# A change to a kernel

A Trainium2 kernel in raw Bass. Each change is traced through the code before it is run; then its result is given, and at the end why.

## The inputs

From the reference program:

~~~python
kernel_name = 'mk_vit_tower_d2_tok_img1024_r4_b76f5e'
~~~

The reference program's inputs, by name, type and shape:

~~~text
x: float32 [64, 3, 96, 96]
L0_tok_W_lin: float32 [256, 768]
L0_tok_b_lin: float32 [256]
L0_tok_class_token: float32 [1, 1, 256]
L0_tok_position_embeddings: float32 [1, 37, 256]
L0_attn_W_up: float32 [256, 256]
L0_attn_b_up: float32 [256]
L0_attn_conv_w: float32 [128, 3]
L0_attn_conv_b: float32 [128]
L0_attn_W_delta: float32 [128, 128]
L0_attn_b_delta: float32 [128]
L0_attn_W_B: float32 [128, 64]
L0_attn_b_B: float32 [64]
L0_attn_W_C: float32 [128, 64]
L0_attn_b_C: float32 [64]
L0_attn_A_log: float32 [128, 64]
L0_attn_D_skip: float32 [128]
L0_attn_W_down: float32 [128, 256]
L0_attn_b_down: float32 [256]
L0_ffn_gate_weight: float32 [8, 256]
L0_ffn_gate_bias: float32 [8]
L0_ffn_up_weights: float32 [8, 128, 256]
L0_ffn_down_weights: float32 [8, 256, 128]
L0_ffn_shared_up_weight: float32 [512, 256]
L0_ffn_shared_down_weight: float32 [256, 512]
L1_attn_W_dq: float32 [256, 64]
L1_attn_W_uq: float32 [64, 256]
L1_attn_W_dkv: float32 [256, 64]
L1_attn_W_uk: float32 [64, 256]
L1_attn_W_uv: float32 [64, 256]
L1_attn_W_o: float32 [256, 256]
L1_ffn_Wr: float32 [256, 8]
L1_ffn_br: float32 [8]
L1_ffn_W1: float32 [8, 256, 512]
L1_ffn_b1: float32 [8, 512]
L1_ffn_W2: float32 [8, 512, 256]
L1_ffn_b2: float32 [8, 256]
~~~

## The kernel

This version passes the check below. Parts that the changes do not touch are left out, as marked.

~~~python
from contextlib import ExitStack
import concourse.bass as bass
from concourse import mybir
P = 128
NI, L = 64, 37
NP = L - 1
T = NI * L
IC = 8
CH = IC * L
NCH = NI // IC
D, HALVES = 256, 2
FK = 6
# ... lines 13 to 50 left out
ds = bass.ds
# ... lines 52 to 56 left out
         ("before", P), ("not_first", E8 * TT), ("tile_ends", TT), ("one8", E8), ("slot_tile", ST),
# ... lines 58 to 78 left out
def build(nc, small, dense, patches, w_lin, a_rows, up0, dn0, w1, w2, b1, b2, gates_dram, slots,
          rows_dram, delta_dram, h_dram, gate_dram, out):
    with ExitStack() as ctx:
        def sb(name, shape, dt=F32):
            return ctx.enter_context(nc.sbuf_tensor(name, shape, dt))
        def sem(name):
            return ctx.enter_context(nc.semaphore(name))
        RING = SLOTS * STEP
        REST = 16608
        mem = sb("mem", [P, RING + REST])
        AREA = 30720
        def at(off, words, dt=F32):
            v = mem[:, off:off + words]
            return v if dt == F32 else v.bitcast(dt)
        def home(off, words, dt=F32):
            assert off + words <= REST
            return at(RING + off, words, dt)
        hT = home(0, HALVES * T).rearrange("p (a i l) -> p a i l", a=HALVES, i=NI)
        hF = hT.rearrange("p a i l -> p a (i l)")
        hT0 = at(16704, HALVES * T).rearrange("p (a i l) -> p a i l", a=HALVES, i=NI)
        hF0 = hT0.rearrange("p a i l -> p a (i l)")
        xn = home(4736, HALVES * TP).rearrange("p (a t) -> p a t", a=HALVES)
        gflat = home(9600, 2 * E8 * CH)
# ... lines 102 to 107 stand in the diff
        posb = sb("posb", [P, HALVES, L])
        lg = sb("lg", [P, TT, E8])
        sc = sb("sc", [P, TT, E8])
        rt1 = sb("rt1", [P, TT, E8])
        rt2 = sb("rt2", [P, TT, E8])
        rt2b = sb("rt2b", [P, TT, E8])
        pairs = sb("pairs", [P, TT, 2, 6])
        gsum = sb("gsum", [P, TT, 2])
        gsel = sb("gsel", [P, TT, 2])
        red = sb("red", [P, TT])
        area = mem[:, 0:AREA]
        a_off = [0]
        def carve(words, dt=F32):
            v = area[:, a_off[0]:a_off[0] + words]
            a_off[0] += words
            assert a_off[0] <= AREA, a_off[0]
            return v if dt == F32 else v.bitcast(dt)
# ... lines 125 to 146 left out
        a_stat = home(0, 4096, BF16).rearrange("p (g e n) -> p g e n", g=P // 8, e=4)
        delta_in = [home(4096 + n * 1024, 1024, BF16).rearrange("p (g t) -> p g t", g=P // 8) for n in range(2)]
        dx_in = [home(6144 + n * 1280, 1024, BF16).rearrange("p (m x n) -> p m x n", m=GROUPS, x=4)
                 for n in range(INJ)]
        b_in = [home(6144 + n * 1280 + 1024, 256, BF16).rearrange("p (m n) -> p m n", m=GROUPS)
                for n in range(INJ)]
        yF = home(9984, T)
        y3 = yF.rearrange("p (i l) -> p i l", i=NI)
        c_win = home(12352, SLOTS * 256)
        c_win4 = c_win.rearrange("p (s j w) -> p s j w", s=2 * SLOTS, j=4)
        c_all = home(14400, PAIRS * L).rearrange("p (q l) -> p q l", q=PAIRS)
        y_rows = [home(15584 + n * 512, 512) for n in range(2)]
# ... lines 159 to 210 left out
        ps = ctx.enter_context(nc.psum_tensor("ps", [P, 8, 512], F32))
        def S(name):
            o, w = AT[name]
            return sm[:, o:o + w]
        def W(name):
            o, w = WAT[name]
            return wd[:, o:o + w]
        ident = S("ident")
        w_up = W("w_up").rearrange("p (k n) -> p k n", k=2)
        gate_w = W("gate_w").rearrange("p (k n) -> p k n", k=2)
        w_r = W("w_r").rearrange("p (k n) -> p k n", k=2)
        w_dqkv = W("w_dqkv").rearrange("p (k n) -> p k n", k=2)
        w_u = W("w_u")
        w_o = W("w_o").rearrange("p (k n) -> p k n", k=2)
        small_in, dense_in, patches_first = sem("small_in"), sem("dense_in"), sem("patches_first")
        lin_in = [sem("lin_in0"), sem("lin_in1")]
        patches_in = [sem("patches_in0"), sem("patches_in1")]
        ffn0_in, ffn1_in = sem("ffn0_in"), sem("ffn1_in")
# ... lines 229 to 235 stand in the diff
        zc_ps, z_copied, c_copied = sem("zc_ps"), sem("z_copied"), sem("c_copied")
        soft_step, delta_ready, dx_ready = sem("soft_step"), sem("delta_ready"), sem("dx_ready")
        right_ready, soft_abs = sem("right_ready"), sem("soft_abs")
        a_in, a_exp, a_step, a_ready = sem("a_in"), sem("a_exp"), sem("a_step"), sem("a_ready")
        b_ps, b_biased, b_split = sem("b_ps"), sem("b_biased"), sem("b_split")
        dx_ps, piece_copied, piece_cut = sem("dx_ps"), sem("piece_copied"), sem("piece_cut")
        h_out, gate_out, kept_back = sem("h_out"), sem("gate_out"), sem("kept_back")
        zeros_set = sem("zeros_set")
        delta_out, factors_out = sem("delta_out"), sem("factors_out")
        delta_loaded = [sem("delta_loaded0"), sem("delta_loaded1")]
        inject_in = [sem(f"inject_in{n}") for n in range(INJ)]
        decay_ps, decayed = sem("decay_ps"), sem("decayed")
        injected, multed, added = sem("injected"), sem("multed"), sem("added")
        window, read_ps = sem("window"), sem("read_ps")
        y_evicted, y_turned, y_copied = sem("y_evicted"), sem("y_turned"), sem("y_copied")
        y_added, y_gated = sem("y_added"), sem("y_gated")
        down_ps, scan_h = sem("down_ps"), sem("scan_h")
# ... lines 253 to 281 left out
        wo_ps, attn_h = sem("wo_ps"), sem("attn_h")
# ... lines 283 to 293 left out
                    step(NCH - 2 + cj, cj, p, False, cj == 0)
            last()
        def ahead(c, cj, p, d):
            return (c, cj, p + d) if p + d < 4 else (c + 1, 1 - cj, p + d - 4)
        def tile(i, u):
            return i * 4 + (u + 2), u % 2, (u + 2) % 4
        def half(i, u):
            return i * 2 + (u + 2) // 2
        def quarter(i, u):
            return i + (u + 2) // 4
        def slot_tiles(eng, step):
            for u in range(-2, 4):
                step(0, u)
            with eng.Fori(1, ST // 4 - 1) as i:
                for u in range(4):
                    step(i, u)
            for u in range(4):
# ... lines 311 to 329 stand in the diff
            nc.scalar.activation(sq[:, j, :, :], xn[:, :, ds(c * CH, CH)],
                                 ACT.Square).then_inc(LN["squared"], 1)
        def act_rstd(act, s, c, j, bank):
            act.wait_ge(LN["var"], LN_FROM[s] + c + 1)
            act.wait_ge(LN["normed"], LN_FROM[s] + c + 1)
            nc.scalar.activation(rstd[:, j, :], ps[:, bank, 0:CH], ACT.Ln,
                                 bias=S("eps")).then_inc(LN["logvar"], 1)
            act.wait_ge(LN["logvar"], LN_FROM[s] + c + 3)
            nc.scalar.activation(rstd[:, j, :], rstd[:, j, :], ACT.Exp,
                                 scale=-0.5).then_inc(LN["rstd"], 1)
        def dve_center(dve, s, c, bank):
            h = hF0 if s == "scan" else hF
            dve.wait_ge(LN["mean"], LN_FROM[s] + c + 1)
# ... lines 343 to 348 stand in the diff
            nc.vector.tensor_tensor(xn[:, :, ds(c * CH, CH)], xn[:, :, ds(c * CH, CH)],
                                    bc(rstd[:, j, :], 1, HALVES),
                                    ALU.mult).then_inc(LN["normed"], 1)
        def staged(eng, step, lag):
            first = lag + lag % 2
            for k in range(first):
                step(k, k % 2, lambda d: k >= d)
            with eng.Fori(first // 2, NCH // 2) as i:
                for j in range(2):
                    step(i * 2 + j, j, lambda d: True)
            for k in range(NCH, NCH + lag):
                step(k, k % 2, lambda d: k - d < NCH)
        def logit_cols(c):
            return ds(c * CH, CH + (TP - T if isinstance(c, int) and c == NCH - 1 else 0))
        def pe_logits(pe, s, ln, c, bank, w):
            cols = logit_cols(c)
            n = CH + (TP - T if isinstance(c, int) and c == NCH - 1 else 0)
            pe.wait_ge(LN["normed"], LN_FROM[ln] + c + 3)
            if not (isinstance(c, int) and c == 0):
                pe.wait_ge(s["logits_copied"], c)
            for k in range(HALVES):
                mm = nc.tensor.matmul(ps[0:E8, bank, 0:n], w[:, k, :], xn[:, k, cols],
                                      start=(k == 0), stop=(k == HALVES - 1))
            mm.then_inc(s["logits"], 1)
        def act_logits(act, s, c, bank):
            cols = logit_cols(c)
            n = CH + (TP - T if isinstance(c, int) and c == NCH - 1 else 0)
            act.wait_ge(s["logits"], c + 1)
            nc.scalar.activation(cwT[:, cols], ps[0:E8, bank, 0:n],
# ... lines 378 to 404 left out
        def piece(c, j, nt):
            if isinstance(c, int) and c < 2:
# ... lines 407 to 409 left out
        def pieces(c, nt):
            return E8 if isinstance(c, int) and c < 2 else nt
        def pe_up(w, row0, cols, bank):
            for k in range(HALVES):
                mm = nc.tensor.matmul(ps[:, bank, 0:CH], w[:, k, row0:row0 + P], xn[:, k, cols],
                                      start=(k == 0), stop=(k == HALVES - 1))
            return mm
        def pe_shared(pe, s, up_w, dn_w):
            for g in range(2 * 4 + 2):
                if g < 8:
                    if g >= 3:
                        pe.wait_ge(s["shared_relu"], g - 2)
                    pe_up(up_w, (E8 + g % 4) * P, ds(g // 4 * CH, CH),
                          5 + g % 3).then_inc(s["shared_up"], 1)
                if g >= 2:
                    g -= 2
                    pe.wait_ge(s["shared_hid"], g + 1)
                    for m in range(HALVES):
                        nc.tensor.matmul(ps[:, 1 + 2 * (g // 4) + m, 0:CH],
                                         dn_w[:, E8 + g % 4, m * P:(m + 1) * P], hid2[:, g % 3, :],
                                         start=(g % 4 == 0), stop=False, skip_group_check=True)
        def act_shared(act, s):
            for g in range(8):
                act.wait_ge(s["shared_up"], g + 1)
                nc.scalar.activation(hid[:, g % 3, :], ps[:, 5 + g % 3, 0:CH],
                                     ACT.Relu).then_inc(s["shared_relu"], 1)
                act.wait_ge(s["shared_relu"], g + 1)
                nc.scalar.activation(hid2[:, g % 3, :], hid[:, g % 3, :],
                                     ACT.Square).then_inc(s["shared_hid"], 1)
        def pe_moe(pe, s, ln, nt, up_w, dn_w):
# ... lines 440 to 446 stand in the diff
                if not on(0):
                    return
                n = pieces(c, nt)
# ... lines 450 to 456 stand in the diff
                        pe.wait_ge(s["relu"], g + 1)
                        pe_up(up_w, j * P, ds(c * CH, CH), 5 + b).then_inc(s["up"], 1)
                    if j == 0:
                        pe.wait_ge(s["h"], c + 1)
                    if j >= 2:
                        g, b = piece(c, j - 2, nt)
                        pe.wait_ge(s["hid"], g + 4)
                        for m in range(HALVES):
                            mm = nc.tensor.matmul(ps[:, 1 + 2 * cj + m, 0:CH],
                                                  dn_w[:, j - 2, m * P:(m + 1) * P], hid2[:, b, :],
                                                  start=(j == 2 and n == nt), stop=(j == n + 1),
                                                  skip_group_check=True)
                mm.then_inc(s["down"], 1)
            staged(pe, step, 1)
            return norm_mean
        def act_exp(act, ready, done, sign):
            act.wait_ge(ready, 1)
# ... lines 474 to 478 left out
                    return
                n = pieces(c, nt)
                for j in range(n):
                    g, b = piece(c, j, nt)
                    act.wait_ge(s["up"], g + 1)
                    act.wait_ge(s["hid"], g + 1)
                    nc.scalar.activation(hid[:, b, :], ps[:, 5 + b, 0:CH],
                                         ACT.Relu).then_inc(s["relu"], 1)
                    if on(1) and j == 6:
                        act_square(act, ln, c - 1, 1 - cj)
                if on(1):
                    act_rstd(act, ln, c - 1, 1 - cj, 0)
            staged(act, step, 1)
        def dve_moe(dve, s, ln, nt):
            dve.sem_inc(s["hid"], 3)
            dve.sem_inc(s["h"], 2)
# ... lines 495 to 500 stand in the diff
                start = isinstance(c, int) and c == 0
                if start:
                    dve.wait_ge(s["gates_first"], 16)
                else:
                    dve.wait_ge(gates_in, (c - cj) * 8 + 16)
                for j in range(pieces(c, nt)):
                    if start and j == EF:
                        dve.wait_ge(gates_in, 16)
                    g, b = piece(c, j, nt)
                    dve.wait_ge(s["relu"], g + 4)
                    a = hid[:, b, :]
                    if j < E8:
                        nc.vector.tensor_tensor(hid3[:, b, :], a, gbc[:, cj, j, :],
                                                ALU.mult).then_inc(s["gate1"], 1)
                        dve.wait_ge(s["gate1"], c * E8 + j + 1)
                        factor = hid3[:, b, :]
                    else:
                        factor = a
# ... lines 519 to 530 stand in the diff
                sp.dma_start(gbc[:, cj, experts, :],
                             gates_dram[experts, ds(c * CH, CH)].partition_broadcast(P)
                             ).then_inc(done or s["gates_in0" if cj == 0 else "gates_in1"], 16)
            sp.wait_ge(s["cwT_first"], 1)
            sp.dma_start(gates_dram[:, 0:512], cwT[:, 0:512]).then_inc(s["gates_out"], 16)
            sp.wait_ge(s["gates_out"], 16)
            load_gates(0, 0, slice(0, EF), s["gates_first"])
            load_gates(0, 0, slice(EF, E8))
            sp.wait_ge(s["cwT"], 4)
            sp.dma_start(gates_dram[:, 512:T], cwT[:, 512:T]).then_inc(s["gates_out"], 16)
            sp.wait_ge(s["gates_out"], 32)
            load_gates(1, 1)
            with sp.Fori(1, NCH // 2) as i:
                for cj in range(2):
                    c = i * 2 + cj
                    sp.wait_ge(s["h"], c + 1)
                    load_gates(c, cj)
# ... lines 548 to 571 left out
        def _(sp):
# ... lines 573 to 577 left out
            def load_patches(c, j):
                if not isinstance(c, int):
                    sp.wait_ge(embedded, c * 2 + 2)
                sp.dma_start(xin[:, j, :, :], patches[ds(c, 1), :, :, :].rearrange(
# ... lines 582 to 591 left out
            sp.wait_ge(embedded, 4 + 2 * NCH)
            sp.dma_start(h_dram, hF0).then_inc(h_out, 16)
# ... lines 594 to 662 left out
            sp.dma_start(hF, h_dram).then_inc(kept_back, 16)
# ... lines 664 to 674 left out
            sp.wait_ge(scan_h, NCH + 2)
# ... lines 676 to 678 left out
            sp.wait_ge(attn_h, NCH)
# ... lines 680 to 684 left out
            def load_rows(i, u, first=False):
# ... lines 686 to 688 left out
                sp.dma_start(slot_row[r], slots[ds(s * P, P), :]).then_inc(slots_in[r], 16)
# ... lines 690 to 697 left out
        def _(pool):
            nc.gpsimd.memset(ones[:], 1.0 / D).then_inc(consts_set, 1)
# ... lines 700 to 719 left out
            nc.gpsimd.tensor_tensor(a_term, a_part[0], a_part[1], ALU.add).then_inc(a_step, 1)
            pool.wait_ge(a_step, 9)
            nc.gpsimd.tensor_tensor(a_term, a_term, a_part[2], ALU.add).then_inc(a_step, 1)
# ... lines 723 to 732 left out
            pool.wait_ge(LN["normed"], LN_FROM["scan"] + NCH + 2)
# ... lines 734 to 797 left out
        def _(pe):
            ln = "scan"
            def pe_embed(k, j, on):
# ... lines 801 to 803 left out
                            pe.wait_ge(lin_in[0], 16)
                            pe.wait_ge(patches_first, 16)
                        if start and f == FK // 2:
                            pe.wait_ge(lin_in[1], 16)
                            pe.wait_ge(patches_in[0], 16)
                        mm = nc.tensor.matmul(ps[:, 2 * j + m, 0:IC * NP],
                                              wl[:, f, m * P:(m + 1) * P], xin[:, j, f, :],
                                              start=(f == 0), stop=(f == FK - 1))
                    return mm
                if on(0):
                    start = isinstance(k, int) and k == 0
                    if not start:
                        pe.wait_ge(patches_in[j], (k - j) * 8 + 16)
                    if not isinstance(k, int):
                        pe.wait_ge(embedded, k * 2 + 2)
                    products(0, start)
                if isinstance(k, int) and k == 1:
# ... lines 821 to 827 stand in the diff
                if on(2):
                    c = k - 2
                    pe.wait_ge(dense_in, 16)
                    pe.wait_ge(LN["normed"], LN_FROM[ln] + c + 3)
                    pe.wait_ge(up_right, c + 1)
                    for m in range(2):
                        for f in range(HALVES):
                            mm = nc.tensor.matmul(ps[:, 6 + m, 0:CH], w_up[:, f, m * P:(m + 1) * P],
                                                  xn[:, f, ds(c * CH, CH)],
                                                  start=(f == 0), stop=(f == 1))
                    mm.then_inc(up_ps, 1)
                if on(1):
                    pe_var(pe, ln, k - 1, 1 - j, 5)
            staged(pe, pe_embed, 2)
            pe.wait_ge(embedded, 4 + 2 * NCH)
            w_b, w_c = W("w_bc")[:, 0:N], W("w_bc")[:, N:2 * N]
            for c in range(NCH):
# ... lines 845 to 854 left out
            pe.wait_ge(LN["normed"], LN_FROM["scan"] + NCH + 2)
# ... lines 856 to 932 left out
                    if t < L:
                        for b, k in quads_made(t, m):
                            if k == 0:
                                pe.wait_ge(delta_loaded[b % 2], 16 * (b // 2 + 1))
                            make_quad(b, k)
            turn_y(NYB - 1)
            ln = "moe0"
            def pe_down(k, j, on):
                if on(0):
                    pe.wait_ge(scan_h, k + 1)
                    pe.wait_ge(y_gated, k + 1)
                    if isinstance(k, int) and k == 0:
                        pe.wait_ge(kept_back, 16 * 4)
                    for m in range(2):
                        mm = nc.tensor.matmul(ps[:, 2 + 2 * j + m, 0:CH],
                                              W("w_down")[:, m * P:(m + 1) * P],
# ... lines 949 to 955 stand in the diff
                if on(3):
                    pe_logits(pe, MOE["moe0"], ln, k - 3, 1, gate_w)
            pe.wait_ge(zeros_set, 5)
            staged(pe, pe_down, 3)
            pe_turn_logits(pe, MOE["moe0"])
            pe.wait_ge(ffn0_in, 32)
            pe_shared(pe, MOE["moe0"], up0s, dn0s)
            pe_turn_weights(pe, MOE["moe0"], 1, rt1)
            last_mean = pe_moe(pe, MOE["moe0"], "attn", 12, up0s, dn0s)
            before_ln = "attn"
            pe.sem_inc(scores_ps, 2)
            pe.sem_inc(p_turned, 2)
            pe.sem_inc(o_ps, 2)
            pe.sem_inc(o_turned, 2)
            pe.sem_inc(wo_ps, 2)
            def compress(c):
                if isinstance(c, int) and c in (1, 2):
                    pe.wait_ge(k_copied, c)
                elif not isinstance(c, int) or c > 2:
                    pe.wait_ge(attn_h, c - 2)
                if not isinstance(c, int) or c > 3:
                    pe.wait_ge(MOE["moe1"]["logits_copied"], c - 3)
                pe.wait_ge(LN["normed"], LN_FROM[before_ln] + c + 3)
                for k in range(HALVES):
                    mm = nc.tensor.matmul(ps[:, 6, 0:CH], w_dqkv[:, k, :], xn[:, k, ds(c * CH, CH)],
                                          start=(k == 0), stop=(k == 1))
                mm.then_inc(cc_ps, 1)
            def queries(c):
                pe.wait_ge(cc_copied, c + 1)
                if not (isinstance(c, int) and c < 3):
                    pe.wait_ge(LN["logvar"], LN_FROM[ln] + c)
# ... lines 987 to 996 left out
            def scores(c, cj, p):
                k = c * 4 + p
                if isinstance(k, int) and k == 0:
                    pe.wait_ge(LN["logvar"], LN_FROM[before_ln] + NCH + 2)
# ... lines 1001 to 1039 left out
            def pe_step(c, cj, p, more2, more1):
# ... lines 1041 to 1055 left out
                    values(*ahead(c, cj, p, 1))
                pe.wait_ge(p_copied, k + 2)
                pe.wait_ge(v_spread, k + 2)
                pe.wait_ge(o_copied, k + 1)
                for im in range(2):
                    nq = 64 if im == 0 else L
                    for ab in range(2 * KG):
                        mm = nc.tensor.matmul(ps[64 * im:64 * im + nq, 5, ab * VB:(ab + 1) * VB],
                                              probT[0:KG * L, ab // KG, ab % KG, 64 * im:64 * im + nq],
                                              vm[p % 2][0:KG * L, im, ab, :], start=True, stop=True)
                mm.then_inc(o_ps, 1)
                if more1 or p < 2:
                    scores(*ahead(c, cj, p, 2))
                if p == 1 and not (isinstance(c, int) and c == 0):
                    if more1:
                        pe.wait_ge(k_copied, c + 2)
                    else:
# ... lines 1073 to 1079 stand in the diff
                if p == 3 and not (isinstance(c, int) and c == 0):
                    pe_var(pe, ln, c - 1, 1 - cj, 7)
                pe.wait_ge(o_scaled, k + 1)
                for a in range(2):
                    mm = nc.tensor.transpose(ps[:, 5, O_T + a * QR:O_T + (a + 1) * QR],
                                             osb[p % 2][0:QR, a, :, :].rearrange("p h d -> p (h d)"),
                                             ident[0:QR, 0:QR])
                mm.then_inc(o_turned, 1)
                if more2 and p == 3:
                    compress(c + 2)
            def pe_last():
# ... lines 1091 to 1097 stand in the diff
                pe_logits(pe, MOE["moe1"], ln, NCH - 1, 6, w_r)
            ln = "moe1"
            attention(pe, pe_first, pe_step, pe_last)
            pe_turn_logits(pe, MOE["moe1"])
            def turn_rows(t):
                n = min(P, T - t * P)
                if t >= 2:
                    pe.wait_ge(rows_copied, t - 1)
                for k in range(HALVES):
                    nc.tensor.transpose(ps[0:n, 3 + t % 2, k * P:(k + 1) * P],
                                        hF[:, k, t * P:t * P + n], ident)
                for k in range(HALVES):
                    mm = nc.tensor.transpose(ps[0:n, 3 + t % 2, D + k * P:D + (k + 1) * P],
                                             xn[:, k, t * P:t * P + n], ident)
                mm.then_inc(rows_ps, 1)
            for t in range(4):
                turn_rows(t)
            pe.wait_ge(chosen, 1)
            onehot = rt1[:].rearrange("p t e -> p (t e)")
            nc.tensor.matmul(ps[:, 1, 0:TT * E8], S("before"), onehot, start=True, stop=True)
            nc.tensor.matmul(ps[:, 2, 0:TT * E8], ones[:], onehot, start=True,
# ... lines 1119 to 1129 left out
            def expert_of(s):
                return pe.value_load(expert_i[0:1, ds(s, 1)], min_val=0, max_val=E8 - 1)
            def hidden(s, j, e):
                pe.wait_ge(x_copied, s + 3)
                pe.wait_ge(hid_biased, s + 1)
                for k in range(2):
                    mm = nc.tensor.matmul(ps[:, 2 + j, 0:HID1], slot_xT[j][:, k, :],
                                          w1s[:, k, ds(e * HID1, HID1)], start=(k == 0), stop=(k == 1))
# ... lines 1138 to 1145 left out
            def outputs(s, j, e):
                pe.wait_ge(hid_copied, s + 3)
                pe.wait_ge(y_biased, s + 1)
                for k in range(4):
                    mm = nc.tensor.matmul(ps[:, 6 + j, 0:D], hid_rT[j][:, k, :],
                                          w2s[:, ds(e * 4 + k, 1), :].rearrange("p o d -> p (o d)"),
# ... lines 1152 to 1154 left out
            def pe_tile(i, u, last=False):
                s, j, r = tile(i, u)
                first = isinstance(i, int) and i == 0 and u == -2
# ... lines 1158 to 1179 left out
        def _(act):
            act.wait_ge(small_in, 16)
            ln = "scan"
            nc.scalar.preload_act_table_set("natural_log_exp_and_others")
            act.sem_inc(LN["logvar"], 2)
# ... lines 1185 to 1188 left out
            def act_embed(k, j, on):
                if on(1):
                    act_square(act, ln, k - 1, 1 - j)
                if on(2):
                    c = k - 2
                    act.wait_ge(up_ps, c + 1)
                    nc.scalar.activation(leftp[:, ds(c * IC, IC), 2:L + 2],
                                         ps[:, 6, 0:CH].rearrange("p (i l) -> p i l", i=IC),
                                         ACT.Identity, bias=S("b_up")[:, 0:1]).then_inc(up_left, 1)
                    nc.scalar.activation(sright[:, ds(c * CH, CH)], ps[:, 7, 0:CH], ACT.Identity,
# ... lines 1199 to 1203 left out
            def act_silu(k, j, on):
# ... lines 1205 to 1208 left out
                if on(1):
                    c = k - 1
                    act.wait_ge(zc_ps, c + 1)
                    nc.scalar.activation(dz[:, ds(c * CH, CH)], ps[:, 1 - j, 0:CH], ACT.Identity,
# ... lines 1213 to 1218 left out
                if on(0):
                    nc.scalar.activation(sright[:, ds(k * CH, CH)], sright[:, ds(k * CH, CH)],
# ... lines 1221 to 1224 left out
            act.wait_ge(LN["normed"], LN_FROM["scan"] + NCH + 2)
# ... lines 1226 to 1335 left out
            def act_step(c, cj, p, more2, more1):
# ... lines 1337 to 1355 left out
                if p == 3 and not (isinstance(c, int) and c == 0):
                    act_rstd(act, ln, c - 1, 1 - cj, 7)
                if p == 2 and not (isinstance(c, int) and c == 0):
                    act_square(act, ln, c - 1, 1 - cj)
                if p == 2 and not (isinstance(c, int) and c < 2):
# ... lines 1361 to 1407 left out
        def _(dve):
# ... lines 1409 to 1415 left out
            for m in range(HALVES):
                pos = S("pos").rearrange("p (a l) -> p a l", a=2)[:, m, :]
                nc.vector.tensor_scalar(posb[:, m, 1:L], pos[:, 1:L], S("b_lin")[:, m:m + 1], None,
                                        ALU.add).then_inc(pos_ready, 1)
                nc.vector.tensor_tensor(posb[:, m, 0:1], pos[:, 0:1], S("cls")[:, m:m + 1],
                                        ALU.add).then_inc(pos_ready, 1)
            dve.wait_ge(pos_ready, 4)
            for m in range(HALVES):
                nc.vector.tensor_copy(hT0[:, m, :, 0], posb[:, m, 0:1].broadcast_to([P, NI])
                                      ).then_inc(pos_ready, 1)
            dve.sem_inc(embedded, 4)
            ln = "scan"
            dve.sem_inc(LN["centered"], 2)
            dve.sem_inc(LN["normed"], 2)
            w = S("conv_w")
            def dve_embed(k, j, on):
                if on(1):
                    dve_center(dve, ln, k - 1, 4)
                if on(0):
                    dve.wait_ge(embedded_ps, k + 1)
                    for m in range(HALVES):
# ... lines 1437 to 1443 stand in the diff
                    images = ds(c * IC, IC)
                    dve.wait_ge(up_left, c + 1)
                    nc.vector.tensor_scalar(cv[:, images, :], leftp[:, images, 0:L], w[:, 0:1],
                                            S("conv_b"), ALU.mult, ALU.add).then_inc(conv_step, 1)
                    for s_ in (1, 2):
                        dve.wait_ge(conv_step, c * 3 + s_)
                        nc.vector.scalar_tensor_tensor(out=cv[:, images, :], in0=leftp[:, images, s_:L + s_],
                                                       scalar=w[:, s_:s_ + 1], in1=cv[:, images, :],
                                                       op0=ALU.mult, op1=ALU.add).then_inc(conv_step, 1)
            staged(dve, dve_embed, 2)
            for q in range(NQ):
                qs = slice(q * QT, (q + 1) * QT)
                dve.wait_ge(z_copied, (q + 1) * NCH // NQ + 2)
                nc.vector.scalar_tensor_tensor(out=delta[:, qs], in0=dz[:, qs], scalar=-1.0,
                                               in1=dz[:, qs], op0=ALU.mult,
                                               op1=ALU.min).then_inc(soft_abs, 1)
            dve.wait_ge(x_ready, NCH)
            for k in range(3):
                n = min(8, THALF - 8 * k)
                dve.wait_ge(b_ps, k + 1)
                for i in range(2):
                    got = ps[:, 4 + k, 0:n * N].rearrange("p (t n) -> p t n", t=n)
                    rest = b_rest[:, 8 * k:8 * k + n, i * N:(i + 1) * N]
                    nc.vector.scalar_tensor_tensor(out=rest, in0=got, scalar=S("own_half")[:, i:i + 1],
                                                   in1=bc(S("b_b")[:, i * N:(i + 1) * N], 1, n),
                                                   op0=ALU.mult, op1=ALU.add).then_inc(b_biased, 1)
            for q in range(NQ):
                qs = slice(q * QT, (q + 1) * QT)
                dve.wait_ge(soft_step, 2 * q + 2)
                nc.vector.scalar_tensor_tensor(out=delta[:, qs], in0=dz[:, qs], scalar=0.0,
                                               in1=delta[:, qs], op0=ALU.max,
                                               op1=ALU.add).then_inc(delta_ready, 1)
# ... lines 1476 to 1506 left out
            def add_injected(t, m):
# ... lines 1508 to 1513 left out
                else:
                    dve.wait_ge(multed, u - GROUPS + 1)
                    nc.vector.tensor_tensor(now, now, got, ALU.add).then_inc(added, 1)
            for u in range(GROUPS * L):
                v = u + 1
                if GROUPS <= v < GROUPS * L:
                    decay_state(v // GROUPS, v % GROUPS)
                add_injected(u // GROUPS, u % GROUPS)
            dve.wait_ge(kept_back, 16 * 4)
            dve.wait_ge(y_copied, NYB)
            for c in range(NCH):
                cs = slice(c * CH, (c + 1) * CH)
                y = images(yF, c * IC, IC)
                nc.vector.scalar_tensor_tensor(out=y, in0=paired(xs1, c * IC, IC), scalar=S("d_skip"),
                                               in1=y, op0=ALU.mult, op1=ALU.add).then_inc(y_added, 1)
                dve.wait_ge(y_added, c + 1)
                nc.vector.tensor_tensor(gated[:, cs], yF[:, cs], sright1[:, cs],
                                        ALU.mult).then_inc(y_gated, 1)
# ... lines 1532 to 1537 stand in the diff
                    for m in range(2):
                        mm = nc.vector.scalar_tensor_tensor(
                            out=hF[:, m, cs], in0=ps[:, 2 + 2 * j + m, 0:CH],
                            scalar=S("b_down")[:, m:m + 1], in1=hF[:, m, cs], op0=ALU.add, op1=ALU.add)
# ... lines 1542 to 1547 stand in the diff
            s = MOE["moe0"]
            dve.wait_ge(s["logits_turned"], 1)
            lgp = ps[:, 0, 0:TT * E8].rearrange("p (t e) -> p t e", t=TT)
            nc.vector.tensor_copy(lg[:], lgp).then_inc(s["lg"], 1)
            dve.wait_ge(s["exp"], 1)
            link(nc.vector.tensor_scalar(sc[:], sc[:], 1.0, None, ALU.add))
            link(nc.vector.reciprocal(sc[:], sc[:]))
            link(nc.vector.tensor_tensor(rt2[:], sc[:], bc(S("gate_b"), 1, TT), ALU.add))
            g4 = rt2[:].rearrange("p t (g e) -> p t g e", g=2)
            link(nc.vector.tensor_tensor(pairs[:, :, :, 0:3], g4[:, :, :, 0:3], g4[:, :, :, 1:4], ALU.add))
            link(nc.vector.tensor_tensor(pairs[:, :, :, 3:5], g4[:, :, :, 0:2], g4[:, :, :, 2:4], ALU.add))
            link(nc.vector.tensor_tensor(pairs[:, :, :, 5:6], g4[:, :, :, 0:1], g4[:, :, :, 3:4], ALU.add))
            link(nc.vector.tensor_reduce(gsum[:], pairs[:], AX, ALU.max))
            link(nc.vector.tensor_tensor(gsel[:, :, 0:1], gsum[:, :, 0:1], gsum[:, :, 1:2], ALU.is_ge))
            link(nc.vector.tensor_scalar(gsel[:, :, 1:2], gsel[:, :, 0:1], -1.0, 1.0, ALU.mult, ALU.add))
            link(nc.vector.tensor_tensor(g4, g4, bc(gsel[:], 3, 4), ALU.mult))
            dve_first_max(link, rt2[:], lg[:], rt1[:])
            link(nc.vector.scalar_tensor_tensor(out=rt2[:], in0=rt1[:], scalar=-1e30, in1=rt2[:],
                                                op0=ALU.mult, op1=ALU.add))
            dve_first_max(link, rt2[:], lg[:], rt2b[:])
            link(nc.vector.tensor_tensor(rt1[:], rt1[:], rt2b[:], ALU.add))
            link(nc.vector.tensor_tensor(rt1[:], rt1[:], sc[:], ALU.mult))
            link(nc.vector.tensor_reduce(red[:], rt1[:], AX, ALU.add))
            link(nc.vector.tensor_scalar(red[:], red[:], 1e-20, None, ALU.add))
# ... lines 1572 to 1584 left out
            def soften(c, cj, p):
# ... lines 1586 to 1589 left out
                nc.vector.tensor_tensor(pr.rearrange("p (a h) l -> p a h l", a=2),
                                        ps[0:QR, 0:2, 0:8 * L].rearrange("p a (h l) -> p a h l", h=8),
                                        bc(bc(S("causal")[0:QR], 1, 8), 1, 2),
                                        ALU.add).then_inc(masked, 1)
# ... lines 1594 to 1610 left out
            def scale_outputs(c, cj, p):
                k = c * 4 + p
                dve.wait_ge(o_ps, k + 3)
                o = ps[0:QR, 5, 0:2 * KG * VB].rearrange("p (x d) -> p x d", x=2 * KG)
                nc.vector.reciprocal(rows[0:QR], o[:, :, KG * DK:VB]).then_inc(inverted, 1)
                dve.wait_ge(inverted, k + 1)
                dve.wait_ge(o_turned, k + 1)
                o = o[:, :, 0:KG * DK].rearrange("p (a b) (h d) -> p a b h d", a=2, h=KG)
                inv = rows[0:QR].rearrange("p (a b) h -> p a b h", a=2)
                for b in range(KG):
                    h0 = min(KG * b, 8 - KG)
                    skip = KG * b - h0
                    ins = nc.vector.tensor_tensor(osb[p % 2][0:QR, :, KG * b:h0 + KG, :],
                                                  o[:, :, b, skip:KG, :],
                                                  bc(inv[:, :, b, skip:KG], 3, DK), ALU.mult)
                ins.then_inc(o_scaled, 1)
            def add_projected(c):
# ... lines 1628 to 1637 stand in the diff
                if more1 or p < 3:
                    spread_values(*ahead(c, cj, p, 1))
                if p == 1 and not (isinstance(c, int) and c == 0):
                    add_projected(c - 1)
                if p == 2 and not (isinstance(c, int) and c == 0):
                    dve_center(dve, ln, c - 1, 7)
                if p == 0 and not (isinstance(c, int) and c < 2):
                    dve_scale(dve, ln, c - 2, cj)
            def dve_last():
# ... lines 1647 to 1652 stand in the diff
            dve.wait_ge(MOE["moe1"]["logits_turned"], 1)
            link(nc.vector.tensor_tensor(lg[:], lgp, bc(S("b_r"), 1, TT), ALU.add))
            dve_first_max(link, lg[:], rt2[:], rt1[:])
            nc.vector.tensor_tensor(rt1[:], rt1[:], bc(S("real"), 2, E8), ALU.mult).then_inc(chosen, 1)
            link(nc.vector.tensor_reduce(red[:], lg[:], AX, ALU.max))
            nc.vector.tensor_tensor(lg[:], lg[:], bc(red[:], 2, E8), ALU.subtract).then_inc(lg1, 1)
            dve.wait_ge(exp1, 1)
            link(nc.vector.tensor_reduce(red[:], sc[:], AX, ALU.add))
            link(nc.vector.reciprocal(red[:], red[:]))
            link(nc.vector.tensor_tensor(sc[:], sc[:], bc(red[:], 2, E8), ALU.mult))
            dve.wait_ge(chosen, 1)
            link(nc.vector.tensor_tensor(rt2[:], rt1[:], sc[:], ALU.mult))
            link(nc.vector.tensor_reduce(gate[:], rt2[:], AX, ALU.add))
            dve.wait_ge(counted, 1)
            totF, runF = tot[:].rearrange("p e t -> p (e t)"), run[:].rearrange("p e t -> p (e t)")
            link(nc.vector.tensor_scalar(tot[:], ps[:, 2, 0:TT * E8].rearrange("p (t e) -> p e t", t=TT),
                                         float(D), None, ALU.mult))
            link(nc.vector.tensor_tensor_scan(runF, S("not_first"), totF, 0.0, ALU.mult, ALU.add))
# ... lines 1671 to 1673 left out
            link(nc.vector.tensor_reduce(ntile[:, 0, :], full, AX, ALU.add))
            link(nc.vector.tensor_tensor_scan(ntile[:, 1, :], S("one8"), ntile[:, 0, :], 0.0, ALU.mult,
                                              ALU.add))
# ... lines 1677 to 1679 left out
            link(nc.vector.tensor_tensor(run[:], run[:], bc(ntile[:, 2, :], 2, TT), ALU.add))
            link(nc.vector.tensor_tensor(rt2[:], run[:].rearrange("p e t -> p t e"),
                                         ps[:, 1, 0:TT * E8].rearrange("p (t e) -> p t e", t=TT), ALU.add))
            link(nc.vector.tensor_tensor(rt2[:], rt2[:], rt1[:], ALU.mult))
            link(nc.vector.tensor_reduce(slot_f[:], rt2[:], AX, ALU.add))
# ... lines 1685 to 1693 left out
            link(nc.vector.tensor_reduce(spare2, owner, AX, ALU.add))
# ... lines 1695 to 1706 left out
            def bias_hidden(s, j):
                e = dve.value_load(expert_i[0:1, ds(s, 1)], min_val=0, max_val=E8 - 1)
                dve.wait_ge(hid_ps, s + 3)
                dve.wait_ge(hid_relu, s + 1)
                nc.vector.tensor_tensor(hid_b[j], ps[:, 2 + j, :], b1r[:, ds(e * HID1, HID1)],
                                        ALU.add).then_inc(hid_biased, 1)
            def finish_rows(i, u):
                s, j, r = tile(i, u)
                e = dve.value_load(expert_i[0:1, ds(s, 1)], min_val=0, max_val=E8 - 1)
                dve.wait_ge(y_ps, s + 3)
                if not (isinstance(i, int) and half(i, u) == 0):
                    dve.wait_ge(y_out[j], half(i, u) * 16)
                nc.vector.tensor_tensor(out_row[j], ps[:, 6 + j, 0:D], b2r[:, ds(e * D, D)],
                                        ALU.add).then_inc(y_biased, 1)
                nc.vector.tensor_copy(slot_token[:, ds(s, 1)],
                                      slot_row[r][:, ROW - 1:ROW].bitcast(I32))
                dve.wait_ge(y_biased, s + 3)
                nc.vector.scalar_tensor_tensor(out=out_row[j], in0=out_row[j],
                                               scalar=slot_row[r][:, 2 * D:2 * D + 1],
                                               in1=slot_row[r][:, 0:D], op0=ALU.mult,
                                               op1=ALU.add).then_inc(y_ready, 1)
            def dve_tile(i, u, last=False):
                s, j, r = tile(i, u)
                bias_hidden(s, j)
                if not (isinstance(i, int) and i == 0 and u == -2):
# ... lines 1732 to 1734 left out
def kernel(**inputs):
# ... lines 1736 to 1760 left out
    pieces = {
# ... lines 1762 to 1781 left out
        "one8": every(np.ones(E8)), "slot_tile": every(np.arange(ST)),
# ... lines 1783 to 1816 left out
    h_dram = nc.dram_tensor("h_kept", (P, HALVES, T), F32, kind="Internal").ap()
# ... lines 1818 to 1822 left out
~~~

## The check

Each version is built for the chip and then run in the instruction-level simulator with its race detector on. The run must end, and the outputs must be finite and agree with the reference within bounds. A version can fail by a data race, a semaphore race, a deadlock, NaN or inf, wrong values, a read of memory that it has not written, or a refusal by the build. The simulator fills memory that was never written with NaN and refuses most reads of bytes that still belong to an earlier tile. The race detector takes semaphore waits and drains, with what follows from them, as order. Queue order serves between TensorE's matmuls and transposes, except in the row-tile case below; on another engine it does not order a compute instruction's write after an earlier compute instruction's read, whatever the distance. It also counts as data races, when nothing orders them, two engines on one PSUM bank and 32-partition quadrant, reads included; two matmuls from different row tiles of one tiling mode into one bank and quadrant; and two Pool instructions in which different Q7 cores both read or both write the same 16 partitions, the cores being counted from each operand's start partition. A wait on an engine's compute instruction covers its earlier compute instructions. Most reads of SBUF or PSUM bytes last written under another tensor's name are refused, padding included.

## Change 1, to the kernel above

~~~diff
--- before.py
+++ after.py
@@ -102,6 +102,7 @@
         gbc = gflat.rearrange("p (a e t) -> p a e t", a=2, e=E8)
         sq = home(14336, 2 * HALVES * CH).rearrange("p (j k t) -> p j k t", j=2, k=HALVES)
         rstd = home(15520, 2 * CH).rearrange("p (j t) -> p j t", j=2)
+        hsum = home(16112, CH)
         wd = at(29952, NDENSE)
         sm = sb("sm", [P, NSMALL])
         ones = sb("ones", [P, P])
@@ -229,7 +230,7 @@
         consts_set = sem("consts_set")
         pos_ready = sem("pos_ready")
         embedded_ps, embedded = sem("embedded_ps"), sem("embedded")
-        LN = {n: sem(f"ln_{n}") for n in ("mean", "centered", "squared", "var", "logvar", "rstd", "normed")}
+        LN = {n: sem(f"ln_{n}") for n in ("summed", "mean", "centered", "squared", "folded", "var", "logvar", "rstd", "normed")}
         LN_FROM = {"scan": 0, "moe0": NCH, "attn": 2 * NCH, "moe1": 3 * NCH}
         up_ps, up_left, up_right = sem("up_ps"), sem("up_left"), sem("up_right")
         conv_step, x_ready = sem("conv_step"), sem("x_ready")
@@ -311,19 +312,14 @@
                 step(ST // 4 - 1, u, last=(u == 3))
         block = ctx.enter_context(nc.Block())
         def pe_mean(pe, s, c, bank, deep=1):
-            h = hF0 if s == "scan" else hF
+            pe.wait_ge(LN["summed"], LN_FROM[s] + c + 1)
             pe.wait_ge(LN["centered"], LN_FROM[s] + c + 3 - deep)
-            for k in range(HALVES):
-                mm = nc.tensor.matmul(ps[:, bank, 0:CH], ones[:], h[:, k, ds(c * CH, CH)],
-                                      start=(k == 0), stop=(k == HALVES - 1))
-            mm.then_inc(LN["mean"], 1)
+            nc.tensor.matmul(ps[:, bank, 0:CH], ones[:], hsum, start=True, stop=True).then_inc(LN["mean"], 1)
         def pe_var(pe, s, c, j, bank, deep=1):
-            pe.wait_ge(LN["squared"], LN_FROM[s] + c + 1)
+            pe.wait_ge(LN["folded"], LN_FROM[s] + c + 1)
             pe.wait_ge(LN["logvar"], LN_FROM[s] + c + 3 - deep)
-            for k in range(HALVES):
-                mm = nc.tensor.matmul(ps[:, bank, 0:CH], ones[:], sq[:, j, k, :],
-                                      start=(k == 0), stop=(k == HALVES - 1))
-            mm.then_inc(LN["var"], 1)
+            nc.tensor.matmul(ps[:, bank, 0:CH], ones[:], sq[:, j, 0, :],
+                             start=True, stop=True).then_inc(LN["var"], 1)
         def act_square(act, s, c, j):
             act.wait_ge(LN["centered"], LN_FROM[s] + c + 3)
             act.wait_ge(LN["logvar"], LN_FROM[s] + c + 1)
@@ -343,6 +339,16 @@
             nc.vector.tensor_tensor(xn[:, :, ds(c * CH, CH)], h[:, :, ds(c * CH, CH)],
                                     bc(ps[:, bank, 0:CH], 1, HALVES),
                                     ALU.subtract).then_inc(LN["centered"], 1)
+        def dve_sum(dve, s, c, ready, n):
+            h = hF0 if s == "scan" else hF
+            dve.wait_ge(ready, n)
+            dve.wait_ge(LN["mean"], LN_FROM[s] + c)
+            nc.vector.tensor_tensor(hsum, h[:, 0, ds(c * CH, CH)], h[:, 1, ds(c * CH, CH)],
+                                    ALU.add).then_inc(LN["summed"], 1)
+        def dve_fold(dve, s, c, j):
+            dve.wait_ge(LN["squared"], LN_FROM[s] + c + 1)
+            nc.vector.tensor_tensor(sq[:, j, 0, :], sq[:, j, 0, :], sq[:, j, 1, :],
+                                    ALU.add).then_inc(LN["folded"], 1)
         def dve_scale(dve, s, c, j):
             dve.wait_ge(LN["rstd"], LN_FROM[s] + c + 1)
             dve.wait_ge(LN["centered"], LN_FROM[s] + c + 3)
@@ -440,7 +446,6 @@
             pe.wait_ge(s["cwT"], 4)
             pe.wait_ge(s["cwT_first"], 1)
             def norm_mean(c):
-                pe.wait_ge(s["h"], c + 3)
                 pe.wait_ge(LN["logvar"], LN_FROM[ln] + c + 2)
                 pe_mean(pe, ln, c, 0)
             def step(c, cj, on):
@@ -450,7 +455,7 @@
                 for j in range(n + 2):
                     if on(1) and j == 5:
                         norm_mean(c - 1)
-                    if on(1) and j == 8:
+                    if on(1) and j == 10:
                         pe_var(pe, ln, c - 1, 1 - cj, 0)
                     if j < n:
                         g, b = piece(c, j, nt)
@@ -495,6 +500,7 @@
             def step(c, cj, on):
                 if not on(0):
                     dve_center(dve, ln, c - 1, 0)
+                    dve_fold(dve, ln, c - 1, 1 - cj)
                     dve_scale(dve, ln, c - 1, 1 - cj)
                     return
                 gates_in = s["gates_in0" if cj == 0 else "gates_in1"]
@@ -519,12 +525,15 @@
                     nc.vector.tensor_tensor(hid2[:, b, :], a, factor, ALU.mult).then_inc(s["hid"], 1)
                     if on(1) and j == 5:
                         dve_center(dve, ln, c - 1, 0)
+                    if on(1) and j == 7:
+                        dve_fold(dve, ln, c - 1, 1 - cj)
                 if on(1):
                     dve_scale(dve, ln, c - 1, 1 - cj)
                 dve.wait_ge(s["down"], c + 1)
                 cs = ds(c * CH, CH)
                 nc.vector.tensor_tensor(hF[:, :, cs], hF[:, :, cs], ps[:, 1 + 2 * cj:3 + 2 * cj, 0:CH],
                                         ALU.add).then_inc(s["h"], 1)
+                dve_sum(dve, ln, c, s["h"], c + 3)
             staged(dve, step, 1)
         def sp_gates(sp, s):
             def load_gates(c, cj, experts=slice(0, E8), done=None):
@@ -821,7 +830,6 @@
                     pe.wait_ge(consts_set, 2)
                     pe.wait_ge(pos_ready, 6)
                 if on(1):
-                    pe.wait_ge(embedded, k * 2 + 4)
                     pe_mean(pe, ln, k - 1, 4)
                 if on(0):
                     products(1).then_inc(embedded_ps, 1)
@@ -949,7 +957,6 @@
                                               gated[:, ds(k * CH, CH)], start=True, stop=True)
                     mm.then_inc(down_ps, 1)
                 if on(1):
-                    pe.wait_ge(scan_h, k + 2)
                     pe_mean(pe, ln, k - 1, 0)
                 if on(2):
                     pe_var(pe, ln, k - 2, j, 6 + j, deep=2)
@@ -1073,7 +1080,6 @@
                         pe.wait_ge(attn_h, c - 1)
                     project(c - 1, 1 - cj)
                 if p == 2 and not (isinstance(c, int) and c == 0):
-                    pe.wait_ge(attn_h, c)
                     pe_mean(pe, ln, c - 1, 7)
                 if p == 2 and not (isinstance(c, int) and c < 2):
                     pe_logits(pe, MOE["moe1"], ln, c - 2, 6, w_r)
@@ -1091,7 +1097,6 @@
                 pe.wait_ge(attn_h, NCH - 1)
                 pe.wait_ge(LN["logvar"], LN_FROM[ln] + NCH + 1)
                 project(NCH - 1, 1)
-                pe.wait_ge(attn_h, NCH)
                 pe_mean(pe, ln, NCH - 1, 7)
                 pe_logits(pe, MOE["moe1"], ln, NCH - 2, 6, w_r)
                 pe_var(pe, ln, NCH - 1, 1, 7)
@@ -1437,7 +1442,9 @@
                         nc.vector.tensor_tensor(hT0[:, m, ds(k * IC, IC), 1:L],
                                                 ps[:, 2 * j + m, 0:IC * NP].rearrange("p (i l) -> p i l", i=IC),
                                                 bc(posb[:, m, 1:L], 1, IC), ALU.add).then_inc(embedded, 1)
+                    dve_sum(dve, ln, k, embedded, k * 2 + 6)
                 if on(1):
+                    dve_fold(dve, ln, k - 1, 1 - j)
                     dve_scale(dve, ln, k - 1, 1 - j)
                 if on(2):
                     c = k - 2
@@ -1532,6 +1539,8 @@
             dve.sem_inc(scan_h, 2)
             ln = "moe0"
             def dve_down(k, j, on):
+                if on(2):
+                    dve_fold(dve, ln, k - 2, j)
                 if on(0):
                     cs = ds(k * CH, CH)
                     dve.wait_ge(down_ps, k + 1)
@@ -1542,6 +1551,8 @@
                     mm.then_inc(scan_h, 1)
                 if on(1):
                     dve_center(dve, ln, k - 1, 0)
+                if on(0):
+                    dve_sum(dve, ln, k, scan_h, k + 3)
                 if on(2):
                     dve_scale(dve, ln, k - 2, j)
             staged(dve, dve_down, 3)
@@ -1628,10 +1639,13 @@
                 dve.wait_ge(wo_ps, c + 3)
                 nc.vector.tensor_tensor(hF[:, :, ds(c * CH, CH)], hF[:, :, ds(c * CH, CH)],
                                         ps[:, 6:8, 0:CH], ALU.add).then_inc(attn_h, 1)
+                dve_sum(dve, ln, c, attn_h, c + 1)
             def dve_first():
                 soften(0, 0, 0)
                 spread_values(0, 0, 0)
             def dve_step(c, cj, p, more2, more1):
+                if p == 3 and not (isinstance(c, int) and c == 0):
+                    dve_fold(dve, ln, c - 1, 1 - cj)
                 if more1 or p < 3:
                     soften(*ahead(c, cj, p, 1))
                 scale_outputs(c, cj, p)
@@ -1647,6 +1661,7 @@
                 dve_scale(dve, ln, NCH - 2, 0)
                 add_projected(NCH - 1)
                 dve_center(dve, ln, NCH - 1, 7)
+                dve_fold(dve, ln, NCH - 1, 1)
                 dve_scale(dve, ln, NCH - 1, 1)
             ln = "moe1"
             attention(dve, dve_first, dve_step, dve_last)
~~~

### Trace

**1. The hunks, in order.**
- `hsum = home(16112, CH)`: 296 fp32 words per partition in the home area of `mem`.
- `LN` gains semaphores `summed` and `folded`.
- `pe_mean`: one matmul on `hsum`, waits on `summed`. `pe_var`: one matmul on `sq[:, j, 0, :]`, waits on `folded` where it waited on `squared`.
- New `dve_sum` (writes `hsum`) and `dve_fold` (in place in `sq`).
- `pe_moe`: the wait on `s["h"]` goes; `pe_var` moves from `j == 8` to `j == 10`; bank 0.
- `dve_moe`: fold in the tail step and at `j == 7`; sum after the `h` increment.
- Embedding: PE loses a wait on `embedded`; DVE gains sum and fold (mean in bank 4, var in bank 5).
- `pe_down`/`dve_down`: the `scan_h` wait goes; fold and sum are added (banks 0 and 6+j).
- Attention: two `attn_h` waits go; sum in `add_projected`, fold at `p == 3` and in `dve_last`.

**2. Space of `hsum`.** CH = 8·37 = 296. `rstd` covers 15520 to 15520+592 = 16112, so `hsum` is 16112 to 16408, within REST = 16608. `y_rows[1]` covers 16096 to 16608 and overlaps it, in the same tensor `mem`. Does the moe0 sum overwrite rows still being turned? DVE passes `dve.wait_ge(y_copied, NYB)` before `dve_down`, and a copied block has already been turned. The writers of `y_rows` are left out; by their names they belong to the scan, after the embedding. No fault shows here.

**3. Operands.** Both new vector adds take two fp32 SBUF inputs starting at partition 0, so the two-quadrant hazard in the Trainium skill's VectorE page does not arise. The matmul moves 296 columns, under 512. Arithmetic: ones·(h0+h1) equals the old two-pass sum, likewise for the squares. The values are right.

**4. Embedding, k = 0.** DVE writes `hT0`, raising `embedded` from 4 to 6; `dve_sum` waits for 0·2+6 = 6 and `mean` ≥ 0. Token 0 of each image was written by an earlier DVE copy; is it covered? Yes: the value 6 needs DVE instructions later than that copy, and a wait covers an engine's earlier ones. `summed` becomes 1.

k = 1: PE `pe_mean(0)` needs `summed` ≥ 1 and `centered` ≥ 2 (seeded 2), and runs ahead of `embedded_ps`. DVE centres 0, writes chunk 1, and sums once `mean` ≥ 1, so `hsum` is not overwritten under the matmul. Then fold 0 needs `squared` ≥ 1, which ACT gives from `centered` = 3. PE's `pe_var(0)` needs `folded` ≥ 1. No cycle.

Middle trip k = 4: the removed wait also concerned banks 2j and 2j+1, but `pe.wait_ge(embedded, k * 2 + 2)` under `on(0)` still guards them. Last trip k = 8: mean 7, centre 7, fold 7, scale 7 all run.

**5. Reuse of `sq`.** Can ACT overwrite `sq[:, j]` while fold or var still reads it? `act_square(c)` waits `logvar` ≥ c+1, which with the seed of 2 means chunk c−2's log is done. That needed `var`, which needed `folded`. The order is transitive and closed.

**6. Down projection, moe0, LN_FROM = 8.** k = 1: PE mean 0 needs `summed` ≥ 9, given by DVE at k = 0 after `scan_h` = 3. DVE centres 0, then sums 1 with `mean` ≥ 9. k = 2: DVE begins with fold 0, needing `squared` ≥ 9; chunk 0 was centred at k = 1. PE `pe_var(0)` then needs `folded` ≥ 9. ACT's step here is left out, so where it squares is unseen; nothing printed makes a cycle. The lost `scan_h` wait is implied by `summed`, raised after it.

**7. Expert phase, moe0: `pe_moe(pe, MOE["moe0"], "attn", 12, up0s, dn0s)`, LN_FROM = 16.** The number of experts: the gate view `g4` has two groups of four, and the shared experts are indexed `E8 + g % 4` with nt = 12, so E8 = 8.

`staged(pe, step, 1)` has first = 1+1 = 2, so c = 0 and c = 1 are Python integers. `pieces` returns `E8 if isinstance(c, int) and c < 2 else nt`, which is 8 for both. The loop is `for j in range(n + 2)`, hence j = 0 to 9.

- c = 0: `on(1)` is false; no norm work, as intended.
- c = 1: `on(1)` is true. At j = 5 `norm_mean(0)` is issued. Is `pe_var(0)` issued? Its condition is now `if on(1) and j == 10`, and j stops at 9. It is not issued. The former `j == 8` did lie in that range.
- c a register (2 to 7): n = 12, j = 0 to 13, so j = 10 occurs and issues `pe_var(c - 1)`, that is chunks 1 to 6.

Could a different line issue chunk 0's variance? Within `pe_moe` the loop is followed only by `mm.then_inc(s["down"], 1)`, and the returned `norm_mean` issues a mean only. `pe_moe` has no other variance call.

**8. The consequence, counted.** Before this phase `var` = 16 and `logvar` = 2+16 = 18.
- ACT, c = 1: `act_rstd(act, "attn", 0, ...)` waits `var` ≥ 16+0+1 = 17. It holds 16.
- DVE, c = 1: fold 0 at j = 7 runs, as `range(8)` includes 7. Then `dve_scale(0)` waits `rstd` ≥ 17, which ACT cannot give. DVE stops before `s["down"]`, `h` and sum 1.
- PE, c = 2: at j = 5 at the latest, `norm_mean(1)` waits `logvar` ≥ 16+1+2 = 19, and it holds 18; `pe_mean(1)` would need `summed` ≥ 18, which DVE has not given either. The `pe_var` that could lift `var` lies at j = 10, beyond this wait.

ACT waits for PE, DVE waits for ACT, PE waits for ACT. None can proceed, on any schedule.

**9. Remaining places.** `dve_moe`'s sum waits `s["h"]` ≥ c+3, matching its seed of 2. Fold before scale in the tail is in order. In attention, `dve_sum(c)` waits `attn_h` ≥ c+1, matching `attn_h`'s use elsewhere (`NCH` for all chunks). Fold at `p == 3` comes after the centre at `p == 2`; PE's var at `p == 3` awaits it. ACT's square at `p == 2` precedes both. The tail and the attention places are reached only after the stall.

**10. Weighing.** The sums, folds and buffer reuse are ordered by printed waits up to the expert phase of moe0, and no race or bad read was found there. The certain fault is the missing variance matmul for chunk 0, because `j == 10` exceeds the ten-trip loop at c = 1. The forecast is that the run stops in moe0 with ACT waiting for `var` to reach 17.

Verdict before the run: it deadlocks (chance of passing: 3 in 100).

### Result

The version deadlocked.

~~~text
DeadlockException: Deadlock detected!
simulate(): machine quiescent with 21 timeline(s) still parked — deadlock:
  Core 0: DVE waits for ACT, ACT waits for PE, PE waits for DVE.
  The program has branches, so an instruction said to be still to come may never run.
  Core 0: DVE is stuck at I-10302 (EventSemaphore, just before kernel.py:355): ln_rstd (Sem120) is 16 and must be >= 17. ACT I-8217 (Activation, kernel.py:334) would add 1, but comes 2 instructions after I-8214, where ACT is stuck; 9 more instructions would add to it.
  Core 0: ACT is stuck at I-8214 (EventSemaphore, just before kernel.py:331): ln_var (Sem118) is 16 and must be >= 17. PE I-4398 (Matmult, kernel.py:321) would add 1, but comes 41 instructions after I-4332, where PE is stuck; 8 more instructions would add to it.
  Core 0: PE is stuck at I-4332 (Matmult, kernel.py:470): moe0_hid (Sem186) is 19 and must be >= 20. DVE I-10330 (TensorTensor, kernel.py:525) would add 1, but comes 11 instructions after I-10302, where DVE is stuck; 23 more instructions would add to it.
  Core 0: SP is stuck at I-12009 (FusedRegOps, just before kernel.py:540): moe0_h (Sem188) is 3 and must be >= 4. DVE I-10305 (TensorTensor, kernel
~~~

## Trying a fix

Step 7 found it: `j == 10` lies outside the ten trips of c = 1. ln_var stays 16 of ACT's 17, hence DVE's ln_rstd 16 of 17. PE parks on moe0_hid 19 of 20, before step 8's limit. `j == 9` occurs with 8 or 12 pieces and still follows the fold.

~~~diff
--- before.py
+++ after.py
@@ -456,5 +456,5 @@
                     if on(1) and j == 5:
                         norm_mean(c - 1)
-                    if on(1) and j == 10:
+                    if on(1) and j == 9:
                         pe_var(pe, ln, c - 1, 1 - cj, 0)
                     if j < n:
~~~

At j = 9 PE has issued every up product that DVE needs to reach its fold at j = 7, so the `folded` wait closes no cycle and ACT gets its 17th `var`. Bank 0 stays guarded by `centered` through `squared` and `folded`. The remaining risk is hidden: the attention phase was never reached, and left-out lines there may reuse the words of `hsum` or order the square differently. The printed waits match. Chance of passing: 80 in 100.

The patched version passed the check.

The pass confirms that `j == 9` issues chunk 0's variance matmul in time and that the later phases, attention included, run clean in the simulator; the patched version was not run on a chip. It cures the fault. It adds no wait and keeps every sum and fold; it gives up one trip of the later placement. The former `j == 8` also lies in both ranges and after the up product of piece 7, but was not tested.

## Why change 1 failed

A wait cannot end when the increment that it counts is never issued and the next increment of the same semaphore lies behind a wait in the same cycle. Here chunk 0's increment of `var` is missing, and chunk 1's comes on PE at c = 2, j = 10, after the `hid` wait where PE stands. Before the change, `if on(1) and j == 8` lay inside the loop for 8 pieces as well as for 12, so `pe_moe` issued the increment of each of chunks 0 to 6; it issues none for chunk 7 in any version. A chip would hang too (not run); the Trainium skill's page on debugging hangs names unsatisfiable semaphore waits as a cause.

The trace in hindsight. The forecast was right, by the real cause; step 7 decided it.

One statement in step 8 is false: "PE waits for ACT". PE waits for DVE: at c = 2, j = 2 it stands at the wait for `s["hid"]`, before it reaches the `logvar` wait at j = 5. Step 4 also calls k = 8 the last trip: with a lag of 2, `staged` ends at k = 9, where only the `on(2)` work runs; the chunk 7 work that the step lists does run at k = 8.

Step 2 leaned on names for the left-out `y_rows` writers, and step 6 left ACT's unseen step open. The patched version changes only the trip number and passes, so those doubts are settled for the simulator.

To carry over. When a conditional step inside a loop is moved to a later trip number, recount the loop's length for every value the bound can take, including first chunks with fewer pieces, and check that each wait on that step still has its increment.
